# A change to a kernel

A Trainium2 kernel in Tile for eight cores. Each change is traced through the code before it is run; then its result is given, and at the end why.

## The inputs

From the reference program:

~~~python
kernel_name = 'mk_recurrent_d1_jaxref_r2_12dc44'
~~~

The reference program's inputs, by name, type and shape, before any split over the cores:

~~~text
L0_attn_x: bfloat16 [4, 1024, 1024]
L0_attn_qkv_w: bfloat16 [3072, 1024]
L0_attn_qkv_norm_w: bfloat16 [1024]
L0_attn_proj_w: bfloat16 [1024, 1024]
L0_attn_proj_norm_w: bfloat16 [1024]
L0_attn_norm_w: bfloat16 [1024]
L0_attn_s: bfloat16 [16]
L0_ffn_weight: bfloat16 [1024, 1024]
L0_ffn_bias: bfloat16 [1024]
~~~

## The kernel

This version passes the check below.

~~~python
import concourse.bass as bass
from concourse import mybir
from concourse.libnrt import (
    PhysicalAddress,
    get_dma_mask_from_physical,
    logical_to_physical_core_id,
)
from concourse.kernels.custom_comms.operand import DstId, remote_transfer
from concourse.masks import make_identity
F32 = mybir.dt.float32
BF = mybir.dt.bfloat16
U16 = mybir.dt.uint16
ALU = mybir.AluOpType
AF = mybir.ActivationFunctionType
AX = mybir.AxisListType
ET = mybir.EngineType
EPS32 = 1.1920928955078125e-07
NSTEP = 8
def input_shard_spec():
    hg = ("core_b", "hbm")
    return {
        "L0_attn_x": ("core_a", None, None),
        "L0_attn_proj_w": (hg, None),
        "L0_attn_norm_w": (hg,),
        "L0_attn_proj_norm_w": (hg,),
        "L0_attn_s": (hg,),
        "L0_ffn_weight": (hg, None),
        "L0_ffn_bias": (hg,),
    }
def _peers(arm):
    first = arm.logical - arm.logical % 8
    phys = [
        logical_to_physical_core_id(first + r, arm.node_id_4, trn_type="TRN2")
        for r in range(8)
    ]
    return arm.logical % 8, phys
def _split(me, dsts, total):
    per, taken, out = total // len(dsts), 0, {}
    for d in sorted(dsts, key=lambda d: bin(get_dma_mask_from_physical(me, d)).count("1")):
        free = get_dma_mask_from_physical(me, d) & ~taken
        mine = [e for e in range(16) if free >> e & 1][:per]
        assert len(mine) == per
        out[d] = sum(1 << e for e in mine)
        taken |= out[d]
    return [out[d] for d in dsts]
def kernel(tc, ins, outs):
    with tc.manual_schedule():
        _body(tc, ins, outs)
def _body(tc, ins, outs):
    nc = tc.nc
    x = ins["L0_attn_x"]
    qkv_w = ins["L0_attn_qkv_w"]
    proj_w = ins["L0_attn_proj_w"]
    ffn_w = ins["L0_ffn_weight"]
    out = outs[0]
    V, S, G, T = nc.vector, nc.scalar, nc.gpsimd, nc.tensor
    pools = []
    def pool(**kw):
        p = tc.tile_pool(**kw)
        pools.append(p)
        return p.__enter__()
    const = pool(name="const", bufs=1)
    wpool = pool(name="wpool", bufs=1)
    xin = pool(name="xin", bufs=1)
    hpool = pool(name="hpool", bufs=2)
    small = pool(name="small", bufs=4)
    zpool = pool(name="zpool", bufs=3)
    wkeep = pool(name="wkeep", bufs=1)
    wtmp_cm = tc.tile_pool(name="wtmp", bufs=1)
    wtmp = wtmp_cm.__enter__()
    psM = pool(name="psM", bufs=4, space=bass.MemoryType.PSUM)
    psS = pool(name="psS", bufs=2, space=bass.MemoryType.PSUM)
    psO = pool(name="psO", bufs=1, space=bass.MemoryType.PSUM)
    def sb(shape, dt=F32, name=None):
        return const.tile(shape, dt, name=name)
    wh = [[wtmp.tile([128, 1024], BF, name="wh%d_%d" % (j, i)) for i in range(2)] for j in range(3)]
    wn = {j: wkeep.tile([128, 2, 1024], BF, name="wn%d" % j) for j in (3, 4)}
    ffn_v = ffn_w[:, :].rearrange("(a p) d -> p a d", p=128)
    nc.scalar.dma_start(out=wn[3][:, 0, :], in_=ffn_v[:, 0, :])
    s_row = sb([1, 4], BF, "s_row")
    nc.scalar.dma_start(out=s_row[:], in_=ins["L0_attn_s"][:].unsqueeze(0))
    vec = sb([12, 128], BF, "vec")
    bias_bc = sb([128, 256], BF, "bias_bc")
    pid = nc.sync.partition_id()
    hg, bg = pid % 4, pid // 4
    xt = {}
    def load_x(rnd, bb):
        t = xin.tile([128, 1024], BF, name="xt%d" % bb)
        nc.sync.dma_start(out=t[:], in_=x[bb, bass.ds(hg * 128 + rnd * 512, 128), :])
        xt[rnd, bb] = t
    row0, row1 = hg * 256 + bg * 128, hg * 256 - bg * 128 + 128
    def load_qkv(j, i):
        row = row1 + j * 1024 if i else row0 + j * 1024
        nc.sync.dma_start(out=wh[j][i][:], in_=qkv_w[bass.ds(row, 128), :])
    load_x(0, 0)
    nc.sync.dma_start(out=wn[3][:, 1, :], in_=ffn_v[:, 1, :])
    load_x(0, 1)
    for j in range(3):
        load_qkv(j, 0)
    nc.sync.dma_start(out=vec[0:8, :], in_=ins["L0_attn_qkv_norm_w"][:].rearrange("(k p) -> k p", p=128))
    nc.sync.dma_start(out=vec[8:10, :], in_=ins["L0_attn_norm_w"][:].rearrange("(k p) -> k p", p=128))
    nc.sync.dma_start(out=vec[10:12, :], in_=ins["L0_attn_proj_norm_w"][:].rearrange("(k p) -> k p", p=128))
    nc.sync.dma_start(out=bias_bc[:], in_=ins["L0_ffn_bias"][:].partition_broadcast(128))
    bg_v = nc.vector.partition_id() // 4
    bg_s = nc.scalar.partition_id() // 4
    ones = sb([128, 128], F32, "ones")
    V.memset(ones[:], 1.0)
    onesb = sb([128, 128], BF, "onesb")
    V.memset(onesb[:], 1.0)
    mhalf = sb([128, 4], F32, "mhalf")
    V.memset(mhalf[:], -0.5)
    ident = sb([128, 128], BF, "ident")
    make_identity(nc, ident[:])
    iota_t = sb([128, 128], F32, "iota_t")
    G.iota(iota_t[:], pattern=[[1, 128]], base=0, channel_multiplier=0, allow_small_or_imprecise_dtypes=True)
    diff = sb([128, 128], F32, "diff")
    G.iota(diff[:], pattern=[[1, 128]], base=0, channel_multiplier=-1, allow_small_or_imprecise_dtypes=True)
    rev = sb([128, 1], F32, "rev")
    G.iota(rev[:], pattern=[[1, 1]], base=128, channel_multiplier=-1, allow_small_or_imprecise_dtypes=True)
    V.tensor_scalar(out=diff[:], in0=diff[:], scalar1=0.0, scalar2=None, op0=ALU.max)
    VP, SB = [], []
    for i in range(2):
        VP.append(sb([128, 2, 4, 64], BF, "VP%d" % i))
        t = sb([128, 2, 2, 128], BF, "SB%d" % i)
        G.memset(t[:], 0.0)
        SB.append(t)
    S32 = [sb([128, 2, 2, 64], F32, "S32_%d" % i) for i in range(2)]
    mall = [sb([128, 8, 2], F32, "mall%d" % i) for i in range(3)]
    hT = [[wpool.tile([128, 1028], BF, name="hT%d_%d" % (c, bb)) for bb in range(2)] for c in range(NSTEP)]
    LAST = NSTEP - 1
    yall = [sb([128, 4, 520], BF, "yall%d" % c) for c in range(LAST)]
    yl = [sb([128, 4, 264], BF, "yl%d" % bb) for bb in range(2)]
    dpool = pool(name="dpool", bufs=1, space=bass.MemoryType.DRAM)
    obuf = [dpool.tile([4, 128, 1024], BF, name="obuf%d" % c) for c in range(LAST - 1)]
    ol = [[sb([128, 8, 256], BF, "ol%d_%d" % (c, bb)) for bb in range(2)] for c in range(2)]
    groups = [list(range(8))]
    nsem = [3, 6, NSTEP + 1, NSTEP + 6, 4]
    col = tc.collective(
        replica_groups=groups, sems=sum(nsem),
        shared_outs=[t[:] for t in mall] + [t[:] for h in hT for t in h] + [t[:] for t in yall + yl + obuf + ol[0] + ol[1]])
    cc = col.__enter__()
    free_sems = list(cc.sems)
    def take(n):
        r = free_sems[:n]
        del free_sems[:n]
        return r
    sem_m = take(3)
    sem_h = take(6)
    sem_y = take(NSTEP + 1)
    sem_o = take(NSTEP + 4)
    sem_o6 = take(1)
    sem_o5 = take(1) + sem_o[LAST - 2:LAST - 1]
    slots = {"y": take(2), "o": take(2)}
    def m_key(i):
        return ("o", i - 6)
    def h_key(i):
        return ("y", i - 10)
    unsettled = {}
    def slot_of(key):
        (kind, i) = key
        ring = slots[kind]
        for k in [k for k in unsettled if k[0] == kind and (k[1] - i) % len(ring) == 0]:
            settle(k)
        return ring[i % len(ring)]
    def sent(key, slot, n, src):
        unsettled[key] = (slot, n, src)
    def settle(key):
        if key in unsettled:
            slot, n, src = unsettled.pop(key)
            cc.wait_inc(slot, n, acquire_for_writing=[src], block_collective=True)
    def mean_send(i, src):
        slot = slot_of(m_key(i))
        for arm in tc.SwitchCoreId([ET.Pool], n=256):
            r, phys = _peers(arm)
            tr = []
            for d, m in zip(phys, _split(phys[r], phys, 16)):
                pa = PhysicalAddress.from_phys(d)
                tr.append(remote_transfer(dst_ids=[DstId(rid=pa.rid, pnc=pa.pnc)], dma_engine_mask=m,
                                          remote_sem=sem_m[i].sem, src=src, dst=mall[i][:, r, :]))
            cc.remote_dma_fused(tr, local_sem=slot)
        sent(m_key(i), slot, 16, src)
        cc.wait_inc(sem_m[i], 16, acquire=[mall[i][:]])
    def group_send(key, src, dst_of, sem):
        slot = slot_of(key)
        for arm in tc.SwitchCoreId([ET.Pool], n=256):
            r, phys = _peers(arm)
            me, g0 = phys[r], r - r % 4
            dsts = phys[g0:g0 + 4]
            tr = []
            for d, m in zip(dsts, _split(me, dsts, 16)):
                pa = PhysicalAddress.from_phys(d)
                tr.append(remote_transfer(dst_ids=[DstId(rid=pa.rid, pnc=pa.pnc)], dma_engine_mask=m,
                                          remote_sem=sem.sem, src=src, dst=dst_of(r % 4)))
            cc.remote_dma_fused(tr, local_sem=slot)
        sent(key, slot, 16, src)
    def ln_stats(rnd, bb):
        st = small.tile([128, 2, 6], F32, name="st")
        for i in range(2):
            V.bn_stats(out=st[:, i, :], in_=xt[rnd, bb][:, i * 512:(i + 1) * 512])
        mv = small.tile([128, 2], F32, name="mv")
        V.bn_aggr(out=mv[:], in_=st[:])
        return (mv, *ln_tail(mv[:, 1:2], 1.0))
    def ln_tail(var, scale, eng=V):
        a = small.tile([128, 2], F32, name="xa")
        eng.tensor_scalar(out=a[:, 0:1], in0=var, scalar1=(1.0 + EPS32) * scale, scalar2=EPS32 * 1e-5, op0=ALU.mult, op1=ALU.add)
        eng.tensor_scalar(out=a[:, 1:2], in0=var, scalar1=scale, scalar2=1e-5, op0=ALU.mult, op1=ALU.add)
        ap = small.tile([128, 2], F32, name="xap")
        G.tensor_tensor(out=ap[:], in0=a[:], in1=mhalf[:, 0:2], op=ALU.pow)
        return a, ap
    def ln_sum_act(rnd, bb, eng):
        xv = xt[rnd, bb]
        mv = small.tile([128, 2], F32, name="mv")
        sums = small.tile([128, 2], F32, name="xsum")
        jv = new_z()[:, 0:4, :].rearrange("p k f -> p (k f)")
        S.activation(out=jv, in_=xv[:], func=AF.Copy, accum_out=sums[:, 0:1])
        eng.tensor_scalar(out=mv[:, 0:1], in0=sums[:, 0:1], scalar1=1.0 / 1024, scalar2=None, op0=ALU.mult)
        eng.tensor_scalar(out=mv[:, 1:2], in0=sums[:, 0:1], scalar1=-1.0 / 1024, scalar2=None, op0=ALU.mult)
        return mv, sums, jv
    def ln_sq_act(rnd, bb, mv, sums, jv):
        S.activation(out=jv, in_=xt[rnd, bb][:], func=AF.Square, bias=mv[:, 1:2], accum_out=sums[:, 1:2])
    def ln_ratio(stats, hs, part):
        mv, a, ap = stats
        if part == 0:
            ic = small.tile([128, 2], F32, name="xic")
            V.tensor_scalar(out=ic[:, 0:1], in0=ap[:, 1:2], scalar1=a[:, 0:1], scalar2=ap[:, 0:1], op0=ALU.mult, op1=ALU.mult)
            V.memset(hs[:, 1026:1028], 0.0)
            st_ic[0] = ic
        else:
            ic = st_ic[0]
            V.tensor_copy(out=hs[:, 1024:1025], in_=ic[:, 0:1])
            V.tensor_tensor(out=hs[:, 1025:1026], in0=ic[:, 0:1], in1=hs[:, 1024:1025], op=ALU.subtract)
    st_ic = {}
    def ln_apply(rnd, bb, stats, late=False):
        mv, a, ap = stats
        h = hpool.tile([128, 1024], BF, name="h")
        V.tensor_scalar(out=h[:], in0=xt[rnd, bb][:], scalar1=mv[:, 0:1], scalar2=ap[:, 0:1],
                        op0=ALU.subtract, op1=ALU.mult)
        hs = hpool.tile([128, 1028], BF, name="hsend")
        if not late:
            ln_ratio(stats, hs, 0)
            ln_ratio(stats, hs, 1)
        return h, hs
    def h_transpose(h):
        ps = psM.tile([128, 8, 128], BF, name="psT", tag="mm")
        for k in range(8):
            T.transpose(ps[:, k, :], h[:, k * 128:(k + 1) * 128], ident[:])
        return ps
    def send_h(i, rnd, bb, hs, lo=0, hi=1028):
        group_send(h_key(i), hs[:, lo:hi], lambda g: hT[g + 4 * rnd][bb][:, lo:hi], sem_h[i])
        cc.wait_inc(sem_h[i], 16, acquire=[hT[g + 4 * rnd][bb][:, lo:hi] for g in range(4)])
    wq = wpool.tile([128, 8, 256], BF, name="wq")
    wkv = wpool.tile([128, 8, 512], BF, name="wkv")
    wf = wpool.tile([128, 8, 256], BF, name="wf")
    wp = wpool.tile([128, 8, 256], BF, name="wp")
    wT = [wq[:], wkv[:, :, 0:256], wkv[:, :, 256:512], wf[:], wp[:]]
    wabs = {}
    def w_and(j):
        t = wkeep.tile([128, 1024], BF, name="wabs", bufs=3)
        src = wh[j][0][:] if j < 3 else wn[j][:, bass.ds(bg_v, 1), :].rearrange("p a d -> p (a d)")
        V.tensor_scalar(out=t[:].bitcast(U16), in0=src.bitcast(U16), scalar1=0x7FFF, scalar2=None, op0=ALU.bitwise_and)
        wabs[j] = t
    def w_sum(j, dst):
        for i in range(8):
            T.matmul(dst, lhsT=wabs[j][:, i * 128:(i + 1) * 128], rhs=onesb[:, 0:1], start=i == 0, stop=i == 7)
    def w_tr(j, a):
        ps = psM.tile([128, 8, 128], BF, name="psT", tag="mm")
        for k in range(8):
            src = wh[j][a] if j < 3 else wn[j][:, a, :]
            T.transpose(ps[:, k, :], src[:, k * 128:(k + 1) * 128], ident[:])
        return ps
    def half(t, i, eng):
        b = bg_s if eng is S else bg_v
        return t[:, :, bass.ds(b * -128 + 128 if i else b * 128, 128)]
    def w_ev(j, a, ps, eng):
        if j < 3:
            dst = half(wT[j], a, eng)
        else:
            dst = wT[j][:, :, a * 128:(a + 1) * 128]
        if eng is S:
            S.copy(out=dst, in_=ps[:])
        else:
            V.tensor_copy(out=dst, in_=ps[:])
    def z_act(z, w, inv):
        S.activation(out=z, in_=w, func=AF.Copy, scale=inv, bias=192.0)
    def z_dve(z, w, inv):
        V.tensor_scalar(out=z, in0=w, scalar1=inv, scalar2=192.0, op0=ALU.mult, op1=ALU.add)
    def z_low(z):
        V.tensor_scalar(out=z, in0=z, scalar1=-192.0, scalar2=-1.0, op0=ALU.add, op1=ALU.max)
    def z_high(w, z):
        V.tensor_scalar(out=w, in0=z, scalar1=1.0, scalar2=None, op0=ALU.min)
    def z_high_nw(w, z, nw):
        for k in range(8):
            V.tensor_scalar(out=w[:, k, :], in0=z[:, k, :], scalar1=1.0, scalar2=nw[:, k:k + 1], op0=ALU.min, op1=ALU.mult)
    def new_z():
        return zpool.tile([128, 8, 256], BF, name="z")
    def mean_in(i):
        tot = sb([128, 2], F32, "tot%d" % i)
        V.tensor_reduce(out=tot[:], in_=mall[i][:].rearrange("p r f -> p f r"), axis=AX.X, op=ALU.add)
        return tot
    st = {}
    def warm(n):
        for i in range(n):
            T.matmul(wps[:], lhsT=onesb[:], rhs=wn[3][:, 0, 0:256], start=True, stop=True)
    def htv(c, bb, k):
        return hT[c][bb][:, k * 128:(k + 1) * 128]
    def new_mm():
        return psM.tile([128, 2, 256], F32, name="mm", tag="mm")
    def qk_mm(c, j, ps, bb):
        for p in range(2):
            for k in range(8):
                T.matmul(ps[:, p, bb * 128:(bb + 1) * 128], lhsT=wT[j][:, k, p * 128:(p + 1) * 128],
                         rhs=htv(c, bb, k), start=k == 0, stop=k == 7)
    def q_ev(c, ps):
        qt = work.tile([128, 2, 256], BF, name="qt")
        S.copy(out=qt[:], in_=ps[:])
        if c == 0:
            ffn_ev(0, psf[0])
            ffn_ev(1, psf[1])
        ql = work.tile([128, 2, 2, 128], BF, name="ql")
        V.tensor_tensor(out=ql[:], in0=ps[:].rearrange("q p (b t) -> q p b t", b=2),
                        in1=lamq[:].unsqueeze(2).to_broadcast([128, 2, 2, 128]), op=ALU.mult)
        st["qt", c], st["ql", c] = qt, ql
    def k_ev(c, ps, bb=None):
        if not bb:
            st["kt", c] = work.tile([128, 2, 256], BF, name="kt")
        sl = slice(0, 256) if bb is None else slice(bb * 128, (bb + 1) * 128)
        S.copy(out=st["kt", c][:, :, sl], in_=ps[:, :, sl])
    def tok_mm(c, j, ps, bb, ks=range(8)):
        for k in ks:
            T.matmul(ps[:, bb, :], lhsT=htv(c, bb, k), rhs=wT[j][:, k, :], start=k == 0, stop=k == 7)
    def v_ev(c, ps, bb=None):
        vv = VP[c % 2][:].rearrange("q b h e -> q b (h e)")
        if bb is None:
            S.copy(out=vv, in_=ps[:])
        else:
            S.copy(out=vv[:, bb, :], in_=ps[:, bb, :])
    def scores(c, bbs=(0, 1)):
        last = c == NSTEP - 1
        qt, kt = st["qt", c], st["kt", c]
        nb = len(bbs)
        sps = [psS.tile([128, nb, 2, 128], F32, name="sc") for h in range(2)]
        for i, bb in enumerate(bbs):
            sl = slice(bb * 128, (bb + 1) * 128)
            for p in range(2):
                for h in range(2):
                    hs = slice(64 * h, 64 * h + 64)
                    T.matmul(sps[h][:, i, p, :], lhsT=kt[hs, p, sl], rhs=qt[hs, p, sl], start=True, stop=True)
        if not last:
            kps = [psM.tile([128, 2, 2, 64], BF, name="kps", tag="mm") for h in range(2)]
            for bb in bbs:
                for p in range(2):
                    for h in range(2):
                        hs = slice(64 * h, 64 * h + 64)
                        T.transpose(kps[h][:, bb, p, :], kt[hs, p, bb * 128:(bb + 1) * 128], ident[hs, hs])
        def masked():
            mv = mask[:].rearrange("q (p h) t -> q h p t", h=2)
            for h in range(2):
                pm = work.tile([128, nb, 2, 128], BF, name="pm%d" % nb, bufs=3)
                V.tensor_tensor(out=pm[:], in0=sps[h][:], in1=mv[:, h].unsqueeze(1).to_broadcast([128, nb, 2, 128]), op=ALU.mult)
                for i, bb in enumerate(bbs):
                    st["pr", bb, h] = pm[:, i]
        def decayed():
            kr = work.tile([128, 2, 4, 64], BF, name="kr")
            lv = lamr[:].rearrange("q (p h) -> q h p", h=2)
            for h in range(2):
                V.tensor_tensor(out=kr[:].rearrange("q b (p h) d -> q h b p d", h=2)[:, h], in0=kps[h][:],
                                in1=lv[:, h].unsqueeze(1).unsqueeze(3).to_broadcast([128, 2, 2, 64]), op=ALU.mult)
            st["kr"] = kr
        if c == 0:
            decayed()
        masked()
        if 0 < c < LAST:
            decayed()
    def ops_mm(c, bbs=(0, 1)):
        vp, sbd = VP[c % 2], SB[(c + 1) % 2]
        ql = st["ql", c]
        if c < LAST:
            ops = st["ops"] = psO.tile([128, 2, 2, 128], F32, name="ops")
            dst = {bb: [ops[:, p, bb, :] for p in range(2)] for bb in bbs}
        else:
            (bb,) = bbs
            st["ops", bb] = [psO.tile([128, 128], F32, name=n) for n in ("ops", "kvps")]
            dst = {bb: [t[:] for t in st["ops", bb]]}
        if c > 0:
            for bb in bbs:
                for p in range(2):
                    T.matmul(dst[bb][p], lhsT=sbd[:, bb, p, :], rhs=ql[:, p, bb, :],
                             start=c == LAST or (bb == 0 and p == 0), stop=False)
        for bb in bbs:
            for p in range(2):
                for h in range(2):
                    T.matmul(dst[bb][p][64 * h:64 * h + 64], lhsT=vp[:, bb, 2 * p + h, :],
                             rhs=st["pr", bb, h][:, p, :], start=c == 0,
                             stop=c in (0, LAST) or (bb == 1 and p == 1))
    def kv_mm(c):
        vp, kr = VP[c % 2], st["kr"]
        kvp = psO.tile([128, 2, 2, 64], F32, name="kvps")
        for bb in range(2):
            for p in range(2):
                for h in range(2):
                    T.matmul(kvp[64 * h:64 * h + 64, bb, p, :], lhsT=kr[:, bb, 2 * p + h, :],
                             rhs=vp[:, bb, 2 * p + h, :], start=True, stop=True)
        st["kvp"] = kvp
    def y_scale(c):
        ops = st["ops"]
        ysend = work.tile([128, 520], BF, name="ysend", bufs=3)
        sq = work.tile([128, 2, 2, 128], BF, name="sq")
        S.activation(out=sq[:], in_=ops[:], func=AF.Square)
        for p in range(2):
            V.tensor_scalar(out=ysend[:, p * 256:(p + 1) * 256], in0=ops[:, p, :, :].rearrange("q b t -> q (b t)"),
                            scalar1=nwy[:, p:p + 1], scalar2=None, op0=ALU.mult)
        st["ysend"], st["sq"] = ysend, sq
    def y_scale_last(bb):
        ysend = work.tile([128, 264], BF, name="ysl", bufs=2)
        sq = work.tile([128, 2, 128], BF, name="sql", bufs=2)
        for i in range(2):
            S.activation(out=sq[:, 1 - i, :], in_=st["ops", bb][1 - i][:], func=AF.Square)
            V.tensor_scalar(out=ysend[:, i * 128:(i + 1) * 128], in0=st["ops", bb][i][:], scalar1=nwy[:, i:i + 1],
                            scalar2=None, op0=ALU.mult)
        return ysend, sq
    def stats_last(bb, ysend, sq):
        sps = psM.tile([128, 2], F32, name="stl", tag="mm")
        for p in (1, 0):
            T.matmul(sps[:], lhsT=sq[:, p, :], rhs=stw[:, p, :], start=p == 1, stop=p == 0)
        V.tensor_scalar(out=ysend[:, 256:258], in0=sps[:], scalar1=cst[:, 0:1], scalar2=None, op0=ALU.add)
        V.scalar_tensor_tensor(out=ysend[:, 258:260], in0=sps[:], scalar=cst[:, 0:1], in1=ysend[:, 256:258],
                               op0=ALU.add, op1=ALU.subtract)
        V.memset(ysend[:, 260:264], 0.0)
        i = LAST + bb
        group_send(("y", i), ysend[:], lambda g: yl[bb][:, g, :], sem_y[i])
        cc.wait_inc(sem_y[i], 16, acquire=[yl[bb][:]])
    def kv_add(c):
        s_new, kvp = S32[c % 2], st["kvp"]
        if c == 0:
            V.tensor_copy(out=s_new[:], in_=kvp[:])
        else:
            V.tensor_tensor(out=s_new[:], in0=kvp[:], in1=st["dec"][:], op=ALU.add)
    def kv_post(c):
        s_new, sb_new = S32[c % 2], SB[c % 2]
        for hh in range(2):
            sl = slice(64 * hh, 64 * hh + 64)
            G.tensor_copy(out=sb_new[sl, :, :, 64 * hh:64 * hh + 64], in_=s_new[sl])
        dec = small.tile([128, 2, 2, 64], F32, name="dec", bufs=2)
        G.tensor_tensor(out=dec[:], in0=s_new[:], in1=lamT[:].unsqueeze(1).unsqueeze(3).to_broadcast([128, 2, 2, 64]),
                        op=ALU.mult)
        st["dec"] = dec
    def stats_mm(c):
        sq = st["sq"]
        sps = psS.tile([128, 2, 2], F32, name="sc")
        for bb in range(2):
            for p in range(2):
                T.matmul(sps[:, bb, :], lhsT=sq[:, p, bb, :], rhs=stw[:, p, :], start=p == 0, stop=p == 1)
        ys = st["ysend"][:, 512:520].rearrange("q (b l s) -> q b l s", b=2, l=2)
        V.tensor_scalar(out=ys[:, :, 0, :], in0=sps[:], scalar1=cst[:, 0:1], scalar2=None, op0=ALU.add)
        V.scalar_tensor_tensor(out=ys[:, :, 1, :], in0=sps[:], scalar=cst[:, 0:1], in1=ys[:, :, 0, :], op0=ALU.add, op1=ALU.subtract)
    def send_y(c):
        group_send(("y", c), st["ysend"][:], lambda g: yall[c][:, g, :], sem_y[c])
        cc.wait_inc(sem_y[c], 16, acquire=[yall[c][:]])
    gs = {}
    fs_of = {}
    def ffn_fs(c, eng):
        fs = small.tile([128, 2], F32, name="fs", bufs=6)
        for bb in range(2):
            eng.tensor_tensor(out=fs[:, bb:bb + 1], in0=hT[c][bb][:, 1024:1025], in1=hT[c][bb][:, 1025:1026], op=ALU.add)
        eng.tensor_tensor(out=fs[:], in0=fs[:], in1=meff[:, 1:2].to_broadcast([128, 2]), op=ALU.mult)
        return fs
    def ffn_ev(c, ps):
        fs = fs_of.pop(c) if c in fs_of else ffn_fs(c, V)
        zf = work.tile([128, 2, 256], F32, name="zf")
        for bb in range(2):
            V.scalar_tensor_tensor(out=zf[:, bb, :], in0=ps[:, bb, :], scalar=fs[:, bb:bb + 1], in1=bias_bc[:],
                                   op0=ALU.mult, op1=ALU.add)
        g = work.tile([128, 2, 256], BF, name="g", bufs=4)
        S.activation(out=g[:], in_=zf[:], func=AF.Silu)
        gs[c] = g
    def ffn_ev_last(bb, ps, fs, gl):
        zf = work.tile([128, 2, 256], F32, name="zf")[:, bb, :]
        V.scalar_tensor_tensor(out=zf, in0=ps[:, bb, :], scalar=fs[:, bb:bb + 1], in1=bias_bc[:],
                               op0=ALU.mult, op1=ALU.add)
        S.activation(out=gl[:, bb, :], in_=zf, func=AF.Silu)
    def rr_chain(ya, lo, nb):
        ss = small.tile([128, nb], F32, name="ss%d" % nb)
        V.tensor_reduce(out=ss[:], in_=ya[:, :, lo:lo + 4 * nb].rearrange("q g (b f) -> q b g f", b=nb), axis=AX.XY, op=ALU.add)
        r2 = small.tile([128, nb], F32, name="r2%d" % nb)
        G.tensor_tensor(out=r2[:], in0=ss[:], in1=mhalf[:, 0:nb], op=ALU.pow)
        return r2
    def proj_mm(c, bb, ps):
        ya = yall[c]
        for j in range(8):
            o = (j % 2) * 256 + bb * 128
            T.matmul(ps[:, bb, :], lhsT=ya[:, j // 2, o:o + 128], rhs=wT[4][:, j, :], start=j == 0, stop=j == 7)
    def proj_ev(c, ps, rr):
        g = gs[c]
        tmp = work.tile([128, 2, 256], BF, name="tmp")
        for bb in range(2):
            V.scalar_tensor_tensor(out=tmp[:, bb, :], in0=ps[:, bb, :], scalar=rr[:, bb:bb + 1], in1=g[:, bb, :],
                                   op0=ALU.mult, op1=ALU.mult)
        ob = work.tile([128, 2, 256], BF, name="ob", bufs=4)
        V.tensor_tensor(out=ob[:], in0=tmp[:], in1=xs[:, :, c, :], op=ALU.add)
        return ob
    def send_o(c, ob):
        slot = slot_of(("o", c))
        for arm in tc.SwitchCoreId([ET.Pool, ET.SP], n=256):
            r, phys = _peers(arm)
            pa = PhysicalAddress.from_phys(phys[0])
            (m,) = _split(phys[r], [phys[0]], 8)
            g0 = (r % 4) * 256
            cc.remote_dma_fused([remote_transfer(
                dst_ids=[DstId(rid=pa.rid, pnc=pa.pnc)], dma_engine_mask=m,
                remote_sem=(sem_o5[r // 4] if c == LAST - 2 else sem_o[c]).sem, src=ob[:],
                dst=obuf[c][2 * (r // 4):2 * (r // 4) + 2, :, g0:g0 + 256].rearrange("b p f -> p b f"))], local_sem=slot)
            if r == 0:
                if c == LAST - 2:
                    for bg in range(2):
                        cc.wait_inc(sem_o5[bg], 32, acquire=[obuf[c][2 * bg:2 * bg + 2]])
                        nc.sync.dma_start(out=out[2 * bg:2 * bg + 2, c * 128:(c + 1) * 128, :],
                                          in_=obuf[c][2 * bg:2 * bg + 2])
                else:
                    cc.wait_inc(sem_o[c], 64, acquire=[obuf[c][:]])
                    nc.sync.dma_start(out=out[:, c * 128:(c + 1) * 128, :], in_=obuf[c][:])
        sent(("o", c), slot, 8, ob[:])
    def proj_last(bb, nh=1):
        n = 256 // nh
        res = []
        for h in range(nh):
            ps = new_mm()
            for j in range(8):
                o = (j % 2) * 128
                T.matmul(ps[:, 0, 0:n], lhsT=yl[bb][:, j // 2, o:o + 128], rhs=wT[4][:, j, h * n:(h + 1) * n],
                         start=j == 0, stop=j == 7)
            res.append(ps[:, 0, 0:n])
        return res
    pending = []
    def out_batch(c, bb, ps, g, rr, later=False, mid=None):
        tmp = work.tile([128, 256], BF, name="tmpl")
        ob = work.tile([128, 256], BF, name="obl")
        n = 256 // len(ps)
        for h, p in enumerate(ps):
            sl = slice(h * n, (h + 1) * n)
            V.scalar_tensor_tensor(out=tmp[:, sl], in0=p, scalar=rr, in1=g[:, sl], op0=ALU.mult, op1=ALU.mult)
        if mid:
            mid()
        V.tensor_tensor(out=ob[:], in0=tmp[:], in1=xs[:, bb, c, :], op=ALU.add)
        i = LAST - 1 + 2 * (c - LAST + 1) + bb
        res = ol[c - LAST + 1][bb]
        slot = slot_of(("o", i))
        if c == LAST:
            sems = sem_o[LAST + 1 + 2 * bb:LAST + 3 + 2 * bb]
        else:
            sems = sem_o[LAST - 1 + bb:LAST + bb] + (sem_o6 if bb else [])
        nw = len(sems)
        def store():
            for w in range(nw):
                n = 8 // nw
                cc.wait_inc(sems[w], 8 * n, acquire=[res[:, n * w:n * w + n, :]])
                for bg in range(2 * w // nw, 2 * (w + 1) // nw):
                    nc.sync.dma_start(
                        out=out[2 * bg + bb, c * 128:(c + 1) * 128, :].rearrange("p (h f) -> p h f", h=4),
                        in_=res[:, 4 * bg:4 * bg + 4, :])
        for arm in tc.SwitchCoreId([ET.Pool, ET.SP], n=256):
            r, phys = _peers(arm)
            pa = PhysicalAddress.from_phys(phys[0])
            (m,) = _split(phys[r], [phys[0]], 8)
            cc.remote_dma_fused([remote_transfer(
                dst_ids=[DstId(rid=pa.rid, pnc=pa.pnc)], dma_engine_mask=m,
                remote_sem=sems[r * nw // 8].sem, src=ob[:], dst=res[:, r, :])], local_sem=slot)
            if r == 0:
                for f in pending:
                    f()
                if not later:
                    store()
        pending[:] = [store] if later else []
        sent(("o", i), slot, 8, ob[:])
    def proj_scale():
        tot = mean_in(2)
        V.tensor_scalar(out=meff[:, 2:3], in0=tot[:, 0:1], scalar1=1.0 / (1024 * 1024), scalar2=1e-5, op0=ALU.mult, op1=ALU.max)
        V.reciprocal(out=minv[:, 2:3], in_=meff[:, 2:3])
        G.tensor_scalar(out=cst[:, 1:2], in0=minv[:, 2:3], scalar1=minv[:, 2:3], scalar2=2.0 ** -10, op0=ALU.mult, op1=ALU.mult)
        G.tensor_scalar(out=nw2[:], in0=nw2[:], scalar1=cst[:, 1:2], scalar2=None, op0=ALU.mult)
        G.tensor_copy(out=stw[:, :, 0], in_=nw2[:])
        G.tensor_tensor(out=stw[:, :, 1], in0=nw2[:], in1=stw[:, :, 0], op=ALU.subtract)
        G.tensor_tensor(out=cst[:, 0:1], in0=cst[:, 0:1], in1=cst[:, 1:2], op=ALU.mult)
    def proj_tr():
        zp = new_z()
        st["zp"] = zp
        for a in range(2):
            z_act(zp[:, :, a * 128:(a + 1) * 128], w_tr(4, a)[:], minv[:, 2:3])
    def proj_quant():
        zp = st["zp"]
        z_low(zp[:, :, 0:256])
        z_high(wp[:], zp[:, :, 0:256])
    cps = psO.tile([128, 2, 2, 128], F32, name="ops")
    T.matmul(cps[:, 0, 0, 0:4], lhsT=onesb[0:1, :], rhs=s_row[:], start=True, stop=True)
    s_neg = sb([128, 4], F32, "s_neg")
    V.tensor_scalar(out=s_neg[:], in0=cps[:, 0, 0, 0:4], scalar1=-1.0, scalar2=None, op0=ALU.mult)
    sc_neg = sb([128, 2], F32, "sc_neg")
    sv = s_neg[:].rearrange("p (a b) -> p a b", b=2)
    V.tensor_copy(out=sc_neg[0:64, :], in_=sv[0:64, :, 0])
    V.tensor_copy(out=sc_neg[64:128, :], in_=sv[64:128, :, 1])
    lamq = sb([128, 2, 128], BF, "lamq")
    lamT = sb([128, 2], F32, "lamT")
    mask = sb([128, 4, 128], F32, "mask")
    lamr = sb([128, 4], F32, "lamr")
    wps = psS.tile([128, 256], F32, name="sc")
    pacc = psO.tile([128, 512], F32, name="kvps")
    meff = sb([128, 3], F32, "meff")
    minv = sb([128, 3], F32, "minv")
    msend = [sb([128, 2], F32, "msend%d" % i) for i in range(3)]
    part = sb([128, 8], F32, "part")
    for t in msend:
        V.memset(t[:], 0.0)
    f0 = w_tr(3, 0)
    w_ev(3, 0, f0, S)
    stx = small.tile([128, 2, 6], F32, name="st")
    for i in range(2):
        V.bn_stats(out=stx[:, i, :], in_=xt[0, 0][:, i * 512:(i + 1) * 512])
    w_and(3)
    mvx = small.tile([128, 2], F32, name="mv")
    V.bn_aggr(out=mvx[:], in_=stx[:])
    st00 = (mvx, *ln_tail(mvx[:, 1:2], 1.0))
    f1 = w_tr(3, 1)
    mv1, sum1, jv = ln_sum_act(0, 1, G)
    ln_sq_act(0, 1, mv1, sum1, jv)
    w_ev(3, 1, f1, S)
    w_sum(3, pacc[:, 3:4])
    V.tensor_copy(out=part[:, 3:4], in_=pacc[:, 3:4])
    T.matmul(cps[:, 0, 1, 8:9], lhsT=ones[:], rhs=part[:, 3:4], start=True, stop=True)
    V.tensor_copy(out=msend[1][:, 0:1], in_=cps[:, 0, 1, 8:9])
    mean_send(1, msend[1][:])
    qa = w_tr(0, 0)
    w_and(0)
    w_sum(0, pacc[:, 0:1])
    h00, hs00 = ln_apply(0, 0, st00, late=True)
    hps = []
    for i in range(2):
        ps = psM.tile([128, 4, 128], BF, name="psT", tag="mm")
        for k in range(4):
            T.transpose(ps[:, k, :], h00[:, (4 * i + k) * 128:(4 * i + k + 1) * 128], ident[:])
        hps.append(ps[:].rearrange("p k t -> p (k t)"))
    w_and(1)
    V.tensor_copy(out=hs00[:, 0:512], in_=hps[0])
    send_h(0, 0, 0, hs00, 0, 512)
    a1, ap1 = ln_tail(sum1[:, 1:2], 1.0 / 1024)
    w_and(2)
    totF = mean_in(1)
    V.tensor_scalar(out=minv[:, 1:2], in0=totF[:, 0:1], scalar1=1.0 / (1024 * 1024), scalar2=1e-10, op0=ALU.mult, op1=ALU.add)
    V.tensor_scalar(out=meff[:, 1:2], in0=totF[:, 0:1], scalar1=1.0 / (1024 * 1024), scalar2=None, op0=ALU.mult)
    V.reciprocal(out=minv[:, 1:2], in_=minv[:, 1:2])
    w_sum(1, pacc[:, 1:2])
    w_ev(0, 0, qa, S)
    ka = w_tr(1, 0)
    w_ev(1, 0, ka, S)
    w_sum(2, pacc[:, 2:3])
    warm(3)
    ln_ratio(st00, hs00, 0)
    V.tensor_copy(out=hs00[:, 512:1024], in_=hps[1])
    V.tensor_copy(out=part[:, 0:3], in_=pacc[:, 0:3])
    ln_ratio(st00, hs00, 1)
    send_h(1, 0, 0, hs00, 512, 1028)
    T.matmul(cps[:, 0, 1, 0:3], lhsT=ones[:], rhs=part[:, 0:3], start=True, stop=True)
    h01, hs01 = ln_apply(0, 1, (mv1, a1, ap1), late=True)
    V.tensor_reduce(out=msend[0][:, 0:1], in_=cps[:, 0, 1, 0:3], axis=AX.X, op=ALU.add)
    mean_send(0, msend[0][:])
    z = new_z()
    zf_ = z[:]
    def z_ffn(ks):
        z_dve(zf_[:, ks, :], wf[:, ks, :], minv[:, 1:2])
        z_low(zf_[:, ks, :])
        z_high(wf[:, ks, :], zf_[:, ks, :])
    z_ffn(slice(0, 2))
    warm(1)
    ln_ratio((mv1, a1, ap1), hs01, 0)
    hp = h_transpose(h01)
    vps = psS.tile([128, 12], BF, name="sc")
    T.transpose(vps[:], vec[:], ident[0:12, 0:12])
    vcol = sb([128, 12], F32, "vcol")
    S.copy(out=vcol[:], in_=vps[:])
    hpf = hp[:].rearrange("p k t -> p (k t)")
    S.copy(out=hs01[:, 0:512], in_=hpf[:, 0:512])
    send_h(2, 0, 1, hs01, 0, 512)
    S.copy(out=hs01[:, 512:1024], in_=hpf[:, 512:1024])
    ln_ratio((mv1, a1, ap1), hs01, 1)
    send_h(5, 0, 1, hs01, 512, 1028)
    z_ffn(slice(2, 4))
    z_ffn(slice(4, 8))
    va = w_tr(2, 0)
    w_ev(2, 0, va, S)
    nwq32, nwo32 = vcol[:, 0:8], vcol[:, 8:10]
    stw = sb([128, 2, 2], BF, "stw")
    nw2 = sb([128, 2], F32, "nw2")
    G.tensor_tensor(out=nw2[:], in0=nwo32, in1=nwo32, op=ALU.mult)
    G.tensor_scalar(out=nw2[:], in0=nw2[:], scalar1=EPS32, scalar2=None, op0=ALU.add)
    nwy = sb([128, 2], F32, "nwy")
    G.tensor_tensor(out=nwy[:], in0=nwo32, in1=vcol[:, 10:12], op=ALU.mult)
    cst = sb([128, 4], F32, "cst")
    gate = sb([1, 8], BF, "gate")
    gate32 = sb([1, 2], F32, "gate32")
    nc.sync.dma_start(out=gate32[:], in_=msend[1][0:1, :])
    load_qkv(0, 1)
    nc.sync.dma_start(out=gate[:, 0:2], in_=hs00[0:1, 1024:1026])
    load_qkv(1, 1)
    nc.sync.dma_start(out=gate[:, 2:4], in_=hs01[0:1, 512:514])
    load_qkv(2, 1)
    nc.sync.dma_start(out=wn[4][:], in_=proj_w[:, :].rearrange("(a p) d -> p a d", p=128))
    load_x(1, 1)
    load_x(1, 0)
    xs = wpool.tile([128, 2, NSTEP, 256], BF, name="xs")
    for bb in range(2):
        nc.sync.dma_start(out=xs[:, bb, :, :],
                          in_=x[bb].rearrange("(c p) d -> p c d", p=128)[:, :, bass.ds(hg * 256, 256)])
    def z_raw(z, j):
        z_dve(half(z, 0, V), half(wT[j], 0, V), minv[:, 0:1])
    def z_ps(z, ps):
        z_act(half(z, 1, S), ps[:], minv[:, 0:1])
    early = 4
    psf = {c: psS.tile([128, 2, 256], F32, name="sc") if c < 2 else new_mm() for c in range(early)}
    hi = range(4, 8)
    for ks in (range(2), range(2, 4)):
        for c in range(early):
            tok_mm(c, 3, psf[c], 0, ks)
    totA = mean_in(0)
    qb = w_tr(0, 1)
    V.tensor_scalar(out=meff[:, 0:1], in0=totA[:, 0:1], scalar1=1.0 / (3072 * 1024), scalar2=1e-5, op0=ALU.mult, op1=ALU.max)
    V.reciprocal(out=minv[:, 0:1], in_=meff[:, 0:1])
    m3 = sb([128, 1], F32, "m3")
    G.tensor_scalar(out=m3[:], in0=minv[:, 0:1], scalar1=minv[:, 0:1], scalar2=minv[:, 0:1], op0=ALU.mult, op1=ALU.mult)
    G.tensor_scalar(out=cst[:, 0:1], in0=m3[:], scalar1=m3[:, 0:1], scalar2=1e-6 * EPS32 * 64 * 1024 / 8, op0=ALU.mult, op1=ALU.mult)
    zq, zk, zv = new_z(), new_z(), new_z()
    z_raw(zq, 0)
    z_ps(zq, qb)
    kb = w_tr(1, 1)
    z_raw(zk, 1)
    z_ps(zk, kb)
    z_raw(zv, 2)
    z_low(zq[:])
    z_high_nw(wq[:], zq[:], nwq32)
    for c in range(early):
        tok_mm(c, 3, psf[c], 0, hi)
    z_low(zk[:])
    z_high_nw(wT[1], zk[:], nwq32)
    vb = w_tr(2, 1)
    z_ps(zv, vb)
    w_and(4)
    z_low(zv[:])
    for h in range(4):
        S.activation(out=mask[:, h, :], in_=diff[:], func=AF.Exp, scale=s_neg[:, h:h + 1])
    for p in range(2):
        S.activation(out=lamq[:, p, :], in_=iota_t[:], func=AF.Exp, scale=sc_neg[:, p:p + 1])
    S.activation(out=lamT[:], in_=sc_neg[:], func=AF.Exp, scale=128.0)
    S.activation(out=lamr[:], in_=s_neg[:], func=AF.Exp, scale=rev[:, 0:1])
    for c in range(early):
        fs_of[c] = ffn_fs(c, G)
    G.affine_select(out=mask[:], in_=mask[:], pattern=[[0, 4], [1, 128]], compare_op=ALU.is_ge,
                    fill=0.0, base=0, channel_multiplier=-1)
    for ks in (range(4), hi):
        for c in range(early):
            tok_mm(c, 3, psf[c], 1, ks)
    w_sum(4, pacc[:, 4:5])
    V.tensor_copy(out=part[:, 4:5], in_=pacc[:, 4:5])
    z_high_nw(wT[2], zv[:], nwq32)
    stx = {}
    sums = {bb: ln_sum_act(1, bb, G) for bb in (1, 0)}
    ln_sq_act(1, 1, *sums[1])
    wtmp_cm.__exit__(None, None, None)
    work = pool(name="work", bufs=2, reuse_waits="tile")
    psq = new_mm()
    qk_mm(0, 0, psq, 0)
    T.matmul(cps[:, 0, 1, 9:10], lhsT=ones[:], rhs=part[:, 4:5], start=True, stop=True)
    V.tensor_copy(out=msend[2][:, 0:1], in_=cps[:, 0, 1, 9:10])
    mean_send(2, msend[2][:])
    stx[1] = (sums[1][0], *ln_tail(sums[1][1][:, 1:2], 1.0 / 1024, G))
    qk_mm(0, 0, psq, 1)
    q_ev(0, psq)
    for c in range(LAST):
        psk = new_mm()
        qk_mm(c, 1, psk, 0)
        qk_mm(c, 1, psk, 1)
        k_ev(c, psk)
        if c == 0:
            ffn_ev(2, psf[2])
            ffn_ev(3, psf[3])
        psv = new_mm()
        tok_mm(c, 2, psv, 0)
        tok_mm(c, 2, psv, 1)
        v_ev(c, psv)
        if c == 0:
            proj_scale()
        scores(c)
        if c == 0:
            proj_tr()
            psq = new_mm()
            qk_mm(1, 0, psq, 0)
        else:
            rr = rr_chain(yall[c - 1], 512, 2)
            if c < early:
                psq = new_mm()
                qk_mm(c + 1, 0, psq, 0)
                qk_mm(c + 1, 0, psq, 1)
            else:
                psp = new_mm()
                proj_mm(c - 1, 0, psp)
                proj_mm(c - 1, 1, psp)
        if c < 2:
            for k in ((0, 1), (2, 5))[c]:
                settle(h_key(k))
            h, hs = ln_apply(1, 1 - c, stx[1 - c])
        ops_mm(c)
        kv_mm(c)
        y_scale(c)
        if c == 0:
            ln_sq_act(1, 0, *sums[0])
            stx[0] = (sums[0][0], *ln_tail(sums[0][1][:, 1:2], 1.0 / 1024, G))
        kv_add(c)
        if c == 0:
            qk_mm(1, 0, psq, 1)
        elif c < early:
            psp = new_mm()
            proj_mm(c - 1, 0, psp)
        else:
            psq = new_mm()
            qk_mm(c + 1, 0, psq, 0)
        stats_mm(c)
        send_y(c)
        if 0 < c < early:
            q_ev(c + 1, psq)
            proj_mm(c - 1, 1, psp)
        elif c >= early:
            qk_mm(c + 1, 0, psq, 1)
        kv_post(c)
        if c >= early:
            send_o(c - 1, proj_ev(c - 1, psp, rr))
        if c == 0 or c >= early:
            q_ev(c + 1, psq)
        if c < 2:
            hp = h_transpose(h)
            S.copy(out=hs[:, 0:1024], in_=hp[:].rearrange("p k t -> p (k t)"))
        if 0 < c < early:
            ob = proj_ev(c - 1, psp, rr)
        if c < 2:
            send_h(3 + c, 1, 1 - c, hs)
        if 0 < c < early:
            send_o(c - 1, ob)
        if c == 0:
            proj_quant()
        if c >= early:
            psf[c] = new_mm()
            fs_of[c] = ffn_fs(c, G)
            tok_mm(c, 3, psf[c], 0)
            tok_mm(c, 3, psf[c], 1)
            if c < LAST - 1:
                ffn_ev(c, psf[c])
    c = LAST
    fs = ffn_fs(c, G)
    gl = work.tile([128, 2, 256], BF, name="gl", bufs=1)
    def attn_in(bb):
        psk = new_mm()
        qk_mm(c, 1, psk, bb)
        k_ev(c, psk, bb)
    def attn_v(bb):
        psv = new_mm()
        tok_mm(c, 2, psv, bb)
        v_ev(c, psv, bb)
    attn_in(0)
    ffn_ev(c - 1, psf[c - 1])
    attn_v(0)
    rr6 = rr_chain(yall[c - 1], 512, 2)
    psp = new_mm()
    proj_mm(c - 1, 0, psp)
    scores(c, (0,))
    out_batch(c - 1, 0, [psp[:, 0, :]], gs[c - 1][:, 0, :], rr6[:, 0:1], later=True)
    attn_in(1)
    ops_mm(c, (0,))
    yq = y_scale_last(0)
    attn_v(1)
    stats_last(0, *yq)
    scores(c, (1,))
    psp = new_mm()
    proj_mm(c - 1, 1, psp)
    ops_mm(c, (1,))
    yq = y_scale_last(1)
    psz = [new_mm() for bb in range(2)]
    tok_mm(c, 3, psz[0], 0, range(4))
    stats_last(1, *yq)
    nc.sync.dma_start(out=gate[:, 4:6], in_=yq[0][0:1, 256:258])
    out_batch(c - 1, 1, [psp[:, 1, :]], gs[c - 1][:, 1, :], rr6[:, 1:2])
    tok_mm(c, 3, psz[0], 0, range(4, 8))
    rr = rr_chain(yl[0], 256, 1)
    ffn_ev_last(0, psz[0], fs, gl)
    psl = proj_last(0)
    tok_mm(c, 3, psz[1], 1)
    r1 = []
    def mid():
        r1.append(rr_chain(yl[1], 256, 1))
        ffn_ev_last(1, psz[1], fs, gl)
    out_batch(c, 0, psl, gl[:, 0, :], rr[:, 0:1], mid=mid)
    rr = r1[0]
    psl = proj_last(1, 2)
    out_batch(c, 1, psl, gl[:, 1, :], rr[:, 0:1])
    for key in list(unsettled):
        settle(key)
    col.__exit__(None, None, None)
    for p in reversed(pools):
        p.__exit__(None, None, None)
~~~

## The check

Each version is built for the chip and then run in the instruction-level simulator with its race detector on. The run must end, and the outputs must be finite and agree with the reference within bounds. A version can fail by a data race, a semaphore race, a deadlock, NaN or inf, wrong values, a read of memory that it has not written, or a refusal by the build. The simulator fills memory that was never written with NaN and refuses most reads of bytes that still belong to an earlier tile. Tile gives a tile its slot at its first write; tiles of one tag take their slots in the order in which the code first writes them, while other ready work may be reordered; a deadlock over slots is found when the kernel is built.

## Change 1, to the kernel above

~~~diff
--- before.py
+++ after.py
@@ -533,14 +533,14 @@
     pending = []
     def out_batch(c, bb, ps, g, rr, later=False, mid=None):
         tmp = work.tile([128, 256], BF, name="tmpl")
-        ob = work.tile([128, 256], BF, name="obl")
+        ob = work.tile([128, 256], BF, name="obl", bufs=4)
         n = 256 // len(ps)
         for h, p in enumerate(ps):
             sl = slice(h * n, (h + 1) * n)
             V.scalar_tensor_tensor(out=tmp[:, sl], in0=p, scalar=rr, in1=g[:, sl], op0=ALU.mult, op1=ALU.mult)
+        (G if mid else V).tensor_tensor(out=ob[:], in0=tmp[:], in1=xs[:, bb, c, :], op=ALU.add)
         if mid:
             mid()
-        V.tensor_tensor(out=ob[:], in0=tmp[:], in1=xs[:, bb, c, :], op=ALU.add)
         i = LAST - 1 + 2 * (c - LAST + 1) + bb
         res = ol[c - LAST + 1][bb]
         slot = slot_of(("o", i))
~~~

### Trace

1. The diff, hunk by hunk.
   - `ob = work.tile(..., name="obl", bufs=4)`: pool `work`, tag `obl`, [128, 256] bf16, 512 B per partition, from 2 slots to 4.
   - The residual add `ob = tmp + xs[:, bb, c, :]` moves from after `mid()` to before it.
   - Its engine becomes `G if mid else V`. It touches `tmpl`, `xs` and `obl`. No PSUM bank, semaphore index or shape changes.

2. Which calls change? `out_batch` runs four times: (6,0), (6,1), (7,0) and (7,1). Only (7,0) passes `mid=mid`. In the other three `mid` is None, so the add stays on VectorE right after the `scalar_tensor_tensor`, in the same order as before. Only (7,0) changes engine and order.

3. Operand legality on GpSimd. `tmp` and `ob` come from `work`, and `xs` from `wpool`; all three are SBUF. The Trainium skill's GPSIMD page bars PSUM from that engine, but the PSUM reads stay in the VectorE line `in0=p`. All operands are [128, 256] bf16, and `ALU.add` in a `tensor_tensor` is an ordinary elementwise operation there. Both operands start at partition 0.

4. Who writes the operands first? `tmp[:, sl]` with `len(ps) == 1` gives n = 256 and sl = 0:256, so one VectorE instruction fills the whole row before the add. `xs[:, 0, 7, :]` is filled by the `nc.sync.dma_start` loop over bb. GpSimd reading `xs` is new, but Tile tracks the access and supplies the DMA wait. Every byte of `ob` is written by the add.

5. Does the add need anything from `mid()`? `mid` appends `rr_chain(yl[1], 256, 1)` to `r1` and writes `gl[:, 1, :]` through `ffn_ev_last(1, ...)`. The add reads neither. `scalar=rr` was bound from `yl[0]` before the call. `rr = r1[0]` is read after the call, when `mid` has already run. The new order breaks no dataflow.

6. Slots of `obl`, by hand. Keys are i = LAST - 1 + 2*(c - LAST + 1) + bb: 6, 7, 8, 9. Ring "o" has two semaphores, so `slot_of(("o", 8))` settles key 6 and `slot_of(("o", 9))` settles key 7. With two slots, the third `ob` would reuse the first one, whose send is settled only in the `slot_of` that follows the add. Could a GpSimd add then sit ahead of the Pool wait that frees its slot? With `bufs=4` the four tiles take slots 0, 1, 2, 3, so none is reused and the add waits for no settle. The widened ring removes that cycle.

7. Slots of `tmpl`: still two. The third tile reuses the first, last read by the VectorE add of (6,0); the fourth reuses the second, read by the VectorE add of (6,1). The GpSimd reader of the third tile blocks no later allocation.

8. GpSimd's order in (7,0): the add, then the `pow` of `rr_chain` in `mid`, then the settle of key 6, then the send. The add waits on the VectorE product, which needs `psl`, `rr` and `gl[:, 0, :]`. Those rest on `yl[0]` and on GpSimd work issued earlier. VectorE reaches the product before the reduce of `yl[1]`, so nothing ahead of the add waits on a later Pool instruction. No ring forms.

9. Send after the add: `src=ob[:]` is now written by GpSimd and sent from a Pool arm. Is queue order alone relied on? It would not suffice, since the skill's GPSIMD page says consecutive Pool instructions are no barrier between the Q7 cores. Tile records the write and the DMA's read of `ob` and generates the semaphore; its clocks keep engines and sequencers apart. The code opens no critical section here.

10. Space. `obl` grows by 2 × 512 = 1024 B. A rough sum: const about 62,000, wpool 61,952, xin 4,096, hpool 8,256, small about 3,650, zpool 12,288, wkeep 14,336 and work about 37,500 B before the change, near 204,400 B. Usable space is about 212,992 B, so roughly 7 KiB remains after the change.

11. Values: the same two bf16 inputs, a sum and a bf16 result; the ordinary GpSimd path computes in fp32. Concurrent VectorE work in `mid` can contend for the shared port, which costs time only.

12. Weighing. The riskiest new access is the Pool send reading an `ob` that GpSimd wrote; Tile's tracking of `src=ob[:]` closes it. The possible Pool self-wait is closed by `bufs=4`. No fault remains, so the forecast is a pass.

Verdict before the run: it passes the check (chance of passing: 90 in 100).

### Result

The version passed the check.

## Why change 1 passed

A near version deadlocked:

~~~text
concourse.bass_interp.DeadlockException: Deadlock detected!
Tile obl_9691 (needed by I-9693, InstTensorTensor from kernel.py::541) is waiting for a slot of tag 'obl' (without tag= or offset=, a tile's tag is its name) of pool 'work' (bufs=2); all of that tag's slots are held by obl_8303, obl_9177.
If the tiles on a line above must be live at the same time, raise bufs= for their tag or give some of them another tag.
Core 0, ins I-9697, InstTensorTensor from kernel.py::485 deadlocked waiting for instruction I-9693, InstTensorTensor from kernel.py::541 to start in instruction I-9697
[cut]
~~~

From that version to this one:

~~~diff
--- before.py
+++ after.py
@@ -534,5 +534,5 @@
     def out_batch(c, bb, ps, g, rr, later=False, mid=None):
         tmp = work.tile([128, 256], BF, name="tmpl")
-        ob = work.tile([128, 256], BF, name="obl")
+        ob = work.tile([128, 256], BF, name="obl", bufs=4)
         n = 256 // len(ps)
         for h, p in enumerate(ps):
~~~

The most fragile place is the third `obl` tile, written in call (7,0). There `(G if mid else V).tensor_tensor(out=ob[:], ...)` puts its first write on Pool. With two slots that write needs the tile of call (6,0) released.

That release waits for the send of key 6. The only `settle` for it comes from `slot_of(("o", 8))`, later in the same call. `settle` uses `block_collective=True`, so it runs as a wait on Pool. Pool would hold the add ahead of the wait that frees the add's own slot: a cycle.

`ob = work.tile([128, 256], BF, name="obl", bufs=4)` removes it. Four calls take four slots, so no first write waits for a release.

The near version, which differs only in that argument, shows two links of the cycle; the settle behind them is read from the code. I-9693, the residual add, waits for a slot of `obl` (bufs=2) held by obl_8303 and obl_9177, likely the tiles of (6,0) and (6,1). I-9697, likely the `pow` of `rr_chain` in `mid()`, waits for I-9693 to start.

The kernel before the change also had two slots. Its add ran on VectorE and after `mid()`, so Pool could reach the settle.

The rule comes from the code, the tools' account of `block_collective` and the message.

The trace in hindsight. The forecast was right, and by the real cause. Step 6 decided it: keys 6 to 9 on a ring of two, key 6 settled only by `slot_of(("o", 8))` after the add, and four slots for four tiles.

One sentence is false, without effect on the forecast: step 11 says that VectorE work in `mid` can contend for the shared port. That work is a `tensor_reduce` and a `scalar_tensor_tensor` whose `in0` is in PSUM, and by the Trainium skill's SBUF page neither contends with GpSimd on trn2. The other steps hold. Recounted: `wpool` 61,952 B, `work` 37,536 B before the change, growth 1,024 B, a total near 205,400 B of about 212,992 B.

The pass settles in the check, build and simulator together, the send of a GpSimd-written `ob` (step 9), that the tiles fit (step 10) and the Pool order of step 8. Step 9 rests on Tile's tracking of `src=ob[:]`, inside a builder not printed. A run on a chip: not run.

To carry over. When a tile's first write moves to Pool, check whether the wait that frees an earlier tile of its tag also runs on Pool and later in program order; if so, count the tag's slots against the tiles written before that wait.
